# Experts phase: next tile's up-projections, row transposes and output evacuation overlapped across tile boundaries on PE, ScalarE and VectorE

A Trainium2 kernel in raw Bass, reviewed for correctness before it was run.

## The reference

~~~python
import numpy as np
import jax
import jax.numpy as jnp
def _softmax(x, axis=-1):
    return jax.nn.softmax(x, axis=axis)
def _gelu(x):
    return jax.nn.gelu(x, approximate=True)
def _silu(x):
    return jax.nn.silu(x)
def _sigmoid(x):
    return jax.nn.sigmoid(x)
def _layernorm(x, axis=-1, eps=1e-05):
    m = jnp.mean(x, axis=axis, keepdims=True)
    v = jnp.var(x, axis=axis, keepdims=True)
    return (x - m) / jnp.sqrt(v + eps)
def _scatter_add(tgt, idx, src, axis=0):
    return tgt.at[idx].add(src)
def _segment_sum(src, seg, n):
    return jax.ops.segment_sum(src, seg, n)
kernel_name = 'mk_seq_preln_d1_jaxref_r4_7d0c1f'
def setup_inputs(seed: int=0):
    np.random.seed(seed)
    _w = jnp.asarray
    def _L0_attn_setup():
        import jax, jax.numpy as jnp
        import numpy as np
        HEADS, DIM_HEAD, LANDMARKS, PINV_ITERS = (8, 64, 64, 6)
        WQK_DIM = 64
        CONV_K = 33
        def moore_penrose_pinv(x, iters):
            I = jnp.eye(x.shape[-1], dtype=x.dtype)
            abs_x = jnp.abs(x)
            scale = jnp.max(abs_x.sum(-1)) * jnp.max(abs_x.sum(-2))
            z = jnp.swapaxes(x, -1, -2) / scale
            for _ in range(iters):
                xz = x @ z
                z = 0.25 * z @ (13 * I - xz @ (15 * I - xz @ (7 * I - xz)))
            return z
        def nystrom_attention(x, qkv_w, out_w, out_b, conv_w):
            b, n, d = x.shape
            h, dh, m = (HEADS, DIM_HEAD, LANDMARKS)
            scale = dh ** (-0.5)
            qkv = x @ qkv_w
            q, k, v = jnp.split(qkv, 3, axis=-1)
            split = lambda t: t.reshape(b, n, h, dh).transpose(0, 2, 1, 3)
            q, k, v = (split(q) * scale, split(k), split(v))
            l = n // m
            q_l = q.reshape(b, h, m, l, dh).mean(axis=3)
            k_l = k.reshape(b, h, m, l, dh).mean(axis=3)
            attn1 = jax.nn.softmax(jnp.einsum('bhid,bhjd->bhij', q, k_l), axis=-1)
            attn2 = jax.nn.softmax(jnp.einsum('bhid,bhjd->bhij', q_l, k_l), axis=-1)
            attn3 = jax.nn.softmax(jnp.einsum('bhid,bhjd->bhij', q_l, k), axis=-1)
            attn2_inv = moore_penrose_pinv(attn2, PINV_ITERS)
            out = attn1 @ (attn2_inv @ (attn3 @ v))
            pad = CONV_K // 2
            res = jax.lax.conv_general_dilated(v, conv_w, window_strides=(1, 1), padding=((pad, pad), (0, 0)), dimension_numbers=('NCHW', 'OIHW', 'NCHW'), feature_group_count=h)
            out = out + res
            out = out.transpose(0, 2, 1, 3).reshape(b, n, h * dh)
            return out @ out_w + out_b
        def _reference_tuple_inner(dense, adj_rows, adj_cols, adj_vals, wq, wk, wv_w, wv_b, qkv_w, out_w, out_b, conv_w):
            b, n, d = dense.shape
            xg = nystrom_attention(dense, qkv_w, out_w, out_b, conv_w)
            enc = xg[0] + dense
            q = enc @ wq
            k = enc @ wk
            scores = jnp.einsum('bid,bjd->bij', q, k) / jnp.sqrt(jnp.float32(WQK_DIM))
            data = scores[0]
            contrib = adj_vals * data[adj_rows, adj_cols]
            A_raw = jax.ops.segment_sum(contrib, adj_rows, num_segments=n)
            alpha = jax.nn.softmax(A_raw)
            value = dense @ wv_w + wv_b
            xl = alpha[:, None] * value
            wei = jax.nn.sigmoid(-xl)
            sw = wei * wei
            xo = xl * 2 * sw + 2 * enc * (1 - sw)
            return (xo, A_raw)
        key = jax.random.key(seed)
        ks = jax.random.split(key, 12)
        n, d, E = (2048, 256, 32768)
        inner = HEADS * DIM_HEAD
        s = lambda fan: (1.0 / np.sqrt(fan)).astype(np.float32) if isinstance(fan, np.ndarray) else np.float32(1.0 / np.sqrt(fan))
        return {'dense': jax.random.normal(ks[0], (1, n, d), jnp.float32), 'adj_rows': jax.random.randint(ks[1], (E,), 0, n), 'adj_cols': jax.random.randint(ks[2], (E,), 0, n), 'adj_vals': jax.random.uniform(ks[3], (E,), jnp.float32), 'wq': jax.random.normal(ks[4], (d, WQK_DIM), jnp.float32) * s(d), 'wk': jax.random.normal(ks[5], (d, WQK_DIM), jnp.float32) * s(d), 'wv_w': jax.random.normal(ks[6], (d, d), jnp.float32) * s(d), 'wv_b': jnp.zeros((d,), jnp.float32), 'qkv_w': jax.random.normal(ks[7], (d, 3 * inner), jnp.float32) * s(d), 'out_w': jax.random.normal(ks[8], (inner, d), jnp.float32) * s(inner), 'out_b': jnp.zeros((d,), jnp.float32), 'conv_w': jax.random.normal(ks[9], (HEADS, 1, CONV_K, 1), jnp.float32) * s(CONV_K)}
    _L0_attn_in = _L0_attn_setup()
    def _L0_ffn_setup():
        import jax, jax.numpy as jnp
        import numpy as np
        NUM_EXPERTS = 8
        TOP_K = 2
        FIXED_IDX = 0
        D_MODEL = 256
        D_FF = 1024
        B, S = (4, 512)
        def _route(flat_x, Wr):
            logits = flat_x @ Wr.T
            probs = jax.nn.softmax(logits.astype(jnp.float32), axis=-1).astype(flat_x.dtype)
            fixed_probs = probs[:, FIXED_IDX:FIXED_IDX + 1]
            remaining = probs[:, 1:]
            other_probs, other_local = jax.lax.top_k(remaining, TOP_K - 1)
            other_idx = other_local + 1
            topk_idx = jnp.concatenate([jnp.full((flat_x.shape[0], 1), FIXED_IDX, dtype=jnp.int32), other_idx], axis=1)
            topk_probs = jnp.concatenate([fixed_probs, other_probs], axis=1)
            topk_probs = topk_probs / jnp.clip(topk_probs.sum(axis=-1, keepdims=True), 1e-09)
            gates = jnp.sum(jax.nn.one_hot(topk_idx, NUM_EXPERTS, dtype=topk_probs.dtype) * topk_probs[..., None], axis=1)
            return gates
        key = jax.random.key(seed)
        ks = jax.random.split(key, 5)
        scale_r = 1.0 / np.sqrt(D_MODEL)
        return {'x': jax.random.normal(ks[0], (B, S, D_MODEL), dtype=jnp.float32), 'Wr': jax.random.normal(ks[1], (NUM_EXPERTS, D_MODEL), dtype=jnp.float32) * scale_r, 'W1': jax.random.normal(ks[2], (NUM_EXPERTS, D_FF, D_MODEL), dtype=jnp.float32) * scale_r, 'W2': jax.random.normal(ks[3], (NUM_EXPERTS, D_MODEL, D_FF), dtype=jnp.float32) * (1.0 / np.sqrt(D_FF)), 'W3': jax.random.normal(ks[4], (NUM_EXPERTS, D_FF, D_MODEL), dtype=jnp.float32) * scale_r}
    _L0_ffn_in = _L0_ffn_setup()
    _d = {'L0_attn_dense': _L0_attn_in['dense'], 'L0_attn_adj_rows': _L0_attn_in['adj_rows'], 'L0_attn_adj_cols': _L0_attn_in['adj_cols'], 'L0_attn_adj_vals': _L0_attn_in['adj_vals'], 'L0_attn_wq': _L0_attn_in['wq'], 'L0_attn_wk': _L0_attn_in['wk'], 'L0_attn_wv_w': _L0_attn_in['wv_w'], 'L0_attn_wv_b': _L0_attn_in['wv_b'], 'L0_attn_qkv_w': _L0_attn_in['qkv_w'], 'L0_attn_out_w': _L0_attn_in['out_w'], 'L0_attn_out_b': _L0_attn_in['out_b'], 'L0_attn_conv_w': _L0_attn_in['conv_w'], 'L0_ffn_Wr': _L0_ffn_in['Wr'], 'L0_ffn_W1': _L0_ffn_in['W1'], 'L0_ffn_W2': _L0_ffn_in['W2'], 'L0_ffn_W3': _L0_ffn_in['W3']}
    _x0 = _d['L0_attn_dense']
    _d['L0_attn_dense'] = jax.random.normal(jax.random.fold_in(jax.random.key(seed), 1), (4, 1024, 256), dtype=_x0.dtype)
    del _x0
    return _d
def reference(L0_attn_dense, L0_attn_adj_rows, L0_attn_adj_cols, L0_attn_adj_vals, L0_attn_wq, L0_attn_wk, L0_attn_wv_w, L0_attn_wv_b, L0_attn_qkv_w, L0_attn_out_w, L0_attn_out_b, L0_attn_conv_w, L0_ffn_Wr, L0_ffn_W1, L0_ffn_W2, L0_ffn_W3):
    def _L0_attn_ref(dense, adj_rows, adj_cols, adj_vals, wq, wk, wv_w, wv_b, qkv_w, out_w, out_b, conv_w):
        import jax, jax.numpy as jnp
        import numpy as np
        HEADS, DIM_HEAD, LANDMARKS, PINV_ITERS = (8, 64, 64, 6)
        WQK_DIM = 64
        CONV_K = 33
        def moore_penrose_pinv(x, iters):
            I = jnp.eye(x.shape[-1], dtype=x.dtype)
            abs_x = jnp.abs(x)
            scale = jnp.max(abs_x.sum(-1)) * jnp.max(abs_x.sum(-2))
            z = jnp.swapaxes(x, -1, -2) / scale
            for _ in range(iters):
                xz = x @ z
                z = 0.25 * z @ (13 * I - xz @ (15 * I - xz @ (7 * I - xz)))
            return z
        def nystrom_attention(x, qkv_w, out_w, out_b, conv_w):
            b, n, d = x.shape
            h, dh, m = (HEADS, DIM_HEAD, LANDMARKS)
            scale = dh ** (-0.5)
            qkv = x @ qkv_w
            q, k, v = jnp.split(qkv, 3, axis=-1)
            split = lambda t: t.reshape(b, n, h, dh).transpose(0, 2, 1, 3)
            q, k, v = (split(q) * scale, split(k), split(v))
            l = n // m
            q_l = q.reshape(b, h, m, l, dh).mean(axis=3)
            k_l = k.reshape(b, h, m, l, dh).mean(axis=3)
            attn1 = jax.nn.softmax(jnp.einsum('bhid,bhjd->bhij', q, k_l), axis=-1)
            attn2 = jax.nn.softmax(jnp.einsum('bhid,bhjd->bhij', q_l, k_l), axis=-1)
            attn3 = jax.nn.softmax(jnp.einsum('bhid,bhjd->bhij', q_l, k), axis=-1)
            attn2_inv = moore_penrose_pinv(attn2, PINV_ITERS)
            out = attn1 @ (attn2_inv @ (attn3 @ v))
            pad = CONV_K // 2
            res = jax.lax.conv_general_dilated(v, conv_w, window_strides=(1, 1), padding=((pad, pad), (0, 0)), dimension_numbers=('NCHW', 'OIHW', 'NCHW'), feature_group_count=h)
            out = out + res
            out = out.transpose(0, 2, 1, 3).reshape(b, n, h * dh)
            return out @ out_w + out_b
        def _reference_tuple_inner(dense, adj_rows, adj_cols, adj_vals, wq, wk, wv_w, wv_b, qkv_w, out_w, out_b, conv_w):
            b, n, d = dense.shape
            xg = nystrom_attention(dense, qkv_w, out_w, out_b, conv_w)
            enc = xg[0] + dense
            q = enc @ wq
            k = enc @ wk
            scores = jnp.einsum('bid,bjd->bij', q, k) / jnp.sqrt(jnp.float32(WQK_DIM))
            data = scores[0]
            contrib = adj_vals * data[adj_rows, adj_cols]
            A_raw = jax.ops.segment_sum(contrib, adj_rows, num_segments=n)
            alpha = jax.nn.softmax(A_raw)
            value = dense @ wv_w + wv_b
            xl = alpha[:, None] * value
            wei = jax.nn.sigmoid(-xl)
            sw = wei * wei
            xo = xl * 2 * sw + 2 * enc * (1 - sw)
            return (xo, A_raw)
        return _reference_tuple_inner(dense, adj_rows, adj_cols, adj_vals, wq, wk, wv_w, wv_b, qkv_w, out_w, out_b, conv_w)[0]
    def _L0_ffn_ref(x, Wr, W1, W2, W3):
        import jax, jax.numpy as jnp
        import numpy as np
        NUM_EXPERTS = 8
        TOP_K = 2
        FIXED_IDX = 0
        D_MODEL = 256
        D_FF = 1024
        B, S = (4, 512)
        def _route(flat_x, Wr):
            logits = flat_x @ Wr.T
            probs = jax.nn.softmax(logits.astype(jnp.float32), axis=-1).astype(flat_x.dtype)
            fixed_probs = probs[:, FIXED_IDX:FIXED_IDX + 1]
            remaining = probs[:, 1:]
            other_probs, other_local = jax.lax.top_k(remaining, TOP_K - 1)
            other_idx = other_local + 1
            topk_idx = jnp.concatenate([jnp.full((flat_x.shape[0], 1), FIXED_IDX, dtype=jnp.int32), other_idx], axis=1)
            topk_probs = jnp.concatenate([fixed_probs, other_probs], axis=1)
            topk_probs = topk_probs / jnp.clip(topk_probs.sum(axis=-1, keepdims=True), 1e-09)
            gates = jnp.sum(jax.nn.one_hot(topk_idx, NUM_EXPERTS, dtype=topk_probs.dtype) * topk_probs[..., None], axis=1)
            return gates
        batch, seq, d_model = x.shape
        flat_x = x.reshape(batch * seq, d_model)
        gates = _route(flat_x, Wr)
        out = jnp.zeros_like(flat_x)
        for e in range(NUM_EXPERTS):
            h = jax.nn.silu(flat_x @ W1[e].T) * (flat_x @ W3[e].T)
            out = out + gates[:, e:e + 1] * (h @ W2[e].T)
        return out.reshape(batch, seq, d_model)
    x = L0_attn_dense
    x = x + _L0_attn_ref(_layernorm(x, axis=-1), L0_attn_adj_rows, L0_attn_adj_cols, L0_attn_adj_vals, L0_attn_wq, L0_attn_wk, L0_attn_wv_w, L0_attn_wv_b, L0_attn_qkv_w, L0_attn_out_w, L0_attn_out_b, L0_attn_conv_w)
    x = x + _L0_ffn_ref(_layernorm(x, axis=-1), L0_ffn_Wr, L0_ffn_W1, L0_ffn_W2, L0_ffn_W3)
    return x
_drawn_inputs = setup_inputs
def setup_inputs(seed=0):
    import zlib
    import numpy as np
    out = dict(_drawn_inputs(seed))
    spreads = {'L0_attn_wv_b': (0.0, 2.0), 'L0_attn_out_b': (0.0, 0.1)}
    factors = {'L0_attn_adj_vals': 5.854, 'L0_attn_wq': 7.445, 'L0_attn_wk': 8.0, 'L0_attn_wv_w': 8.0}
    for name, (base, spread) in spreads.items():
        noise = np.random.default_rng([zlib.crc32(name.encode()), seed]).standard_normal(out[name].shape)
        drawn = base * np.exp(spread * noise) if base else spread * noise
        out[name] = jnp.asarray(drawn.astype(out[name].dtype))
    for name, factor in factors.items():
        out[name] = (out[name] * factor).astype(out[name].dtype)
    return out
~~~

## The kernel before

This version passed the check below.

Parts that the change does not touch are left out, as marked.

~~~python
import numpy as np
import concourse.bass as bass
from concourse import mybir
from contextlib import ExitStack
F32 = mybir.dt.float32
F32R = mybir.dt.float32r
I32 = mybir.dt.int32
ACT = mybir.ActivationFunctionType
ALU = mybir.AluOpType
AX = mybir.AxisListType
P = 128
B, N, D = 4, 1024, 256
TOK = B * N
NT = TOK // P
NT0 = N // P
KD = D // P
H, DH, LM = 8, 64, 64
HP = H // 2
PER_LM = N // LM
ITERS = 6
TAPS = 33
PAD = TAPS // 2
WIN = P - 2 * PAD
NWIN = -(-N // WIN)
XT0W = (NWIN - 1) * WIN + P
EDGES = 32768
EC = EDGES // P
EPS = 1e-5
E_, FF = 8, 1024
NCH = FF // P
TS = 256
NRT = (TOK + (E_ - 1) * (TS - 1)) // TS
SLOTS = NRT * TS
# ... lines 34 to 46 left out
def attention(nc, t, dense, w):
    X, XN, VAL, XT0, XG, PS = t["X"], t["XN"], t["VAL"], t["XT0"], t["XG"], t["PS"]
    IDENT = t["IDENT"]
    held = []
    with ExitStack() as ctx:
        def sb(name, shape, dt=F32):
            return ctx.enter_context(nc.sbuf_tensor(name, shape, dt))
        def sem(name):
            held.append(nc.alloc_semaphore(name))
            return held[-1]
        WQK = sb("WQK", [P, KD, 2 * H * DH])
        WQT = sb("WQT", [P, HP, D])
        WKT = sb("WKT", [P, HP, D])
        WV = sb("WV", [P, KD, H * DH])
        WO = sb("WO", [P, HP, D])
        OB = sb("OB", [P, D])
        BAND = sb("BAND", [P, H, WIN])
        HALF1 = sb("HALF1", [P, P])
        EYE = sb("EYE", [P, LM])
        ST = sb("ST", [P, NT, 6])
        MV = sb("MV", [P, NT, 2])
        STD = sb("STD", [P, NT])
        RSTD = sb("RSTD", [P, NT])
        XLT = sb("XLT", [P, KD, B * LM])
        QL = sb("QL", [P, HP, B * LM])
        KL = sb("KL", [P, HP, B * LM])
        MQ = sb("MQ", [P, KD, H * LM])
        MK = sb("MK", [P, KD, H * LM])
        A2 = sb("A2", [P, B * HP, LM])
        R2 = sb("R2", [P, 3, B * HP])
        PAIRMX = sb("PAIRMX", [P, 2])
        ALLMX = sb("ALLMX", [P, 2])
        RSC = sb("RSC", [P, 2])
        A0T = sb("A0T", [P, HP, LM])
        Z = sb("Z", [P, HP, LM])
        ZT = sb("ZT", [P, HP, LM])
        XZT = sb("XZT", [P, HP, LM])
        POLY = sb("POLY", [P, HP, LM])
# ... lines 85 to 89 left out
        AT = sb("AT", [P, HP, N])
        BT = KL[:].rearrange("p c n -> p (c n)").rearrange("p (k n) -> p k n", k=KD)
        VW = MK
        RT = VAL[:, NT // 2:NT, :].rearrange("p t d -> p (t d)").rearrange("p (c n) -> p c n", c=HP)
        DV = sb("DV", [P, HP, DH])
        ETS = sb("ETS", [P, HP, LM])
        G = QL
# ... lines 97 to 118 left out
        NSTEP = 4 * ITERS
        S1_AT = {s: s for s in range(NT0)}
        AT_AT = {s + 2: s for s in range(NT0)}
        S3_AT = {2 * c: c for c in range(HP)}
        PT_AT = {2 * c + 2 + h: (c, h) for c in range(HP) for h in range(2)}
        VW_AT = {11 + i: i for i in range(NWIN)}
        CV_AT = {12 + i: i for i in range(NWIN)}
        BT_AT = {16 + i: i for i in range(4)}
# ... lines 127 to 171 left out
        def _(dve):
# ... lines 173 to 251 left out
            for s in range(NSTEP):
# ... lines 253 to 264 left out
                if s in S3_AT:
                    c = S3_AT[s]
                    dve.wait_ge(s3_done, c + 1)
                    dve.tensor_reduce(R3[:, 0, c:c + 1], PS[:, 4:6, :].rearrange("p b n -> p (b n)"), AX.X,
                                      ALU.max, negate=True).then_inc(s3_max, 1)
                if s - 1 in VW_AT:
                    i = VW_AT[s - 1]
# ... lines 272 to 291 left out
        def _(act):
# ... lines 293 to 312 left out
            for i, dst in enumerate((MK, MQ)):
                act.wait_ge(fold_done, i + 1)
                for k in range(KD):
                    act.activation(dst[:, k, :].rearrange("p (c r j) -> p r c j", c=HP, r=2),
                                   PS[:, 4 + 2 * k:6 + 2 * k, 0:HP * LM].rearrange("p r (c j) -> p r c j", c=HP),
                                   ACT.Copy, scale=DH ** -0.5 if i else 1.0).then_inc(fold_ready, 1)
            for s in range(NSTEP):
                ph, pv = s % 4, bank(1)[:, 0:HP * LM].rearrange("p (c j) -> p c j", j=LM)
# ... lines 321 to 539 left out
GC = 32
NG = EC // GC
R32 = 32
def adjacency(nc, t, rows, cols, vals, wq, wk, wvw, wvb, scores):
    X, XN, VAL, XT0, XG, PS = t["X"], t["XN"], t["VAL"], t["XT0"], t["XG"], t["PS"]
    IDENT, AL, NAL = t["IDENT"], t["AL"], t["NAL"]
    held = []
    with ExitStack() as ctx:
        def sb(name, shape, dt=F32):
            return ctx.enter_context(nc.sbuf_tensor(name, shape, dt))
        def sem(name):
            held.append(nc.alloc_semaphore(name))
            return held[-1]
        WQ = sb("WQ", [P, KD, DH])
        WK = sb("WK", [P, KD, DH])
        WVW = sb("WVW", [P, KD, D])
        WVB = sb("WVB", [P, D])
        ROWS = sb("ROWS", [P, EC], I32)
        COLS = sb("COLS", [P, EC], I32)
        VALS = sb("VALS", [P, EC])
        IDX = sb("IDX", [P, EC], I32)
        RHI = sb("RHI", [P, EC])
        RLO = sb("RLO", [P, EC])
        TMPI = sb("TMPI", [P, 2, EC], I32)
        IOTA = sb("IOTA", [P, R32])
        SEL = sb("SEL", [R32, 4, NT0])
        ZERO = sb("ZERO", [P, R32])
        STG = sb("STG", [P, 2, GC], I32)
        GOT = sb("GOT", [P, 2, GC])
        OHH = sb("OHH", [P, 2, GC, R32])
        OHL = sb("OHL", [P, 2, GC, R32])
        E0T = sb("E0T", [P, KD, N])
        QT = sb("QT", [DH, N])
        KT = sb("KT", [DH, N])
        SC = sb("SC", [P, 2, N])
        XTV = sb("XTV", [P, 2, KD, 2 * P])
        AS = sb("AS", [R32, R32])
        AP_ = sb("AP_", [P, NT0])
        RED = sb("RED", [P, 6])
# ... lines 579 to 605 left out
        def _(pool):
            pool.iota(IOTA[:], pattern=[[1, R32]], base=0, channel_multiplier=0,
                      allow_small_or_imprecise_dtypes=True).then_inc(consts, 1)
            pool.memset(ZERO[:], 0.0).then_inc(consts, 1)
            pool.memset(SEL[:], 0.0).then_inc(sel_set, 1)
# ... lines 611 to 631 left out
        def _(dve):
            mine = Mine(dve, vchain)
            for q in range(4):
                dve.tensor_tensor(XN[:, 2 * q:2 * q + 2, :], XN[:, 2 * q:2 * q + 2, :], XG[:, 2 * q:2 * q + 2, :],
                                  ALU.add).then_inc(enc_ready, 1)
            dve.wait_ge(w_in["rows"], 16)
            dve.wait_ge(w_in["cols"], 16)
            mine.did(dve.tensor_scalar(TMPI[:, 0, :], ROWS[:], N - 1, None, ALU.min))
# ... lines 640 to 724 left out
        def _(pe):
# ... lines 726 to 784 left out
            with pe.Fori(0, NG // 2) as i:
                for u in range(2):
# ... lines 787 to 789 left out
                    last.then_inc(oh_used, 1)
            mm(sums, ZERO[:], ZERO[:], start=False, stop=True).then_inc(a_done, 1)
            pe.wait_ge(as_ready, 1)
            pe.wait_ge(sel_set, 2)
# ... lines 794 to 798 left out
NB = B
NGRP = NT // NB
SUB = TS // P
NSUB = NRT * SUB
ROUTED = E_ - 1
def group(ap, i):
    return ap[:].rearrange("p (b i) d -> p i b d", b=NB)[:, i]
def routing(nc, t, wrt, xh_rows, slots):
    X, XN, VAL, XHH, XHL, PS = t["X"], t["XN"], t["VAL"], t["XHH"], t["XHL"], t["PS"]
    IDENT, AL, NAL, G0, TEX = t["IDENT"], t["AL"], t["NAL"], t["G0"], t["TEX"]
    held = []
    with ExitStack() as ctx:
        def sb(name, shape, dt=F32):
            return ctx.enter_context(nc.sbuf_tensor(name, shape, dt))
        def sem(name):
            held.append(nc.alloc_semaphore(name))
            return held[-1]
        SG = sb("SG", [P, 2, NB * D])
        M = sb("M", [P, 2, NB * D])
        ST = sb("ST2", [P, NT, 6])
        MV = sb("MV2", [P, NT, 2])
        STD = sb("STD2", [P, NT])
        RSTD = sb("RSTD2", [P, NT])
        WR = sb("WR", [P, KD, E_])
        WRH = sb("WRH", [P, KD, E_], F32R)
        WRL = sb("WRL", [P, KD, E_], F32R)
        LG = sb("LG", [P, NT, E_])
        R = sb("RR", [P, 6, NT])
        OH = sb("OH", [P, NT, ROUTED])
        CAND = sb("CAND", [P, NT, ROUTED])
        CNT = sb("CNT", [P, ROUTED, NT])
        CUM = sb("CUM", [P, ROUTED, NT])
        END = sb("END", [P, 4, ROUTED + 1])
        MANY = sb("MANY", [P, ROUTED, TOK // TS])
        MI = sb("MI", [P, TOK // TS])
        TI = sb("TI", [1, NRT])
        TC = sb("TC", [1, NRT, ROUTED])
        TE = sb("TE", [1, NRT])
        RANK = sb("RANK", [P, ROUTED])
        ONES = sb("ONES", [P, P])
        TRI = sb("TRI", [P, P])
        SLOT = sb("SLOT", [P, NT])
        SI = sb("SI", [P, 4, NT], I32)
        META = sb("META", [P, NT, 2])
        INIT = sb("INIT", [P, NSUB, 2])
# ... lines 844 to 855 left out
        def _(sp):
# ... lines 857 to 861 left out
            for i in range(NGRP):
                sp.wait_ge(xh_ready, NB * (i + 1))
                sp.dma_start(xv[i], group(VAL, i)).then_inc(rows_out, 16)
            sp.wait_ge(rows_out, 16 * NGRP)
        @block.gpsimd
        def _(pool):
            pool.iota(META[:].bitcast(I32).rearrange("p (i b) o -> p i b o", b=NB)[:, :, :, 0],
                      pattern=[[P, NGRP], [N, NB]], base=0, channel_multiplier=1).then_inc(meta_set, 1)
            pool.memset(INIT[:, :, 1], 0.0).then_inc(meta_set, 1)
            pool.iota(INIT[:].bitcast(I32)[:, :, 0], pattern=[[0, NSUB]], base=TOK, channel_multiplier=0)\
                .then_inc(meta_set, 1)
            pool.memset(ONES[:], 1.0).then_inc(consts, 1)
            pool.iota(MI[:], pattern=[[TS, TOK // TS]], base=0, channel_multiplier=0,
                      allow_small_or_imprecise_dtypes=True).then_inc(consts, 1)
            pool.iota(TI[:], pattern=[[1, NRT]], base=0, channel_multiplier=0,
                      allow_small_or_imprecise_dtypes=True).then_inc(consts, 1)
            pool.iota(RANK[:], pattern=[[-1, ROUTED]], base=ROUTED + 1, channel_multiplier=0,
                      allow_small_or_imprecise_dtypes=True).then_inc(consts, 1)
            pool.memset(TRI[:], 1.0).then_inc(tri_set, 1)
            pool.wait_ge(tri_set, 1)
# ... lines 882 to 890 left out
        def _(dve):
# ... lines 892 to 927 left out
            low(NGRP - 1)
            dve.wait_ge(lg_ready, NGRP)
            full = [P, NT, E_]
            mine.step(dve.tensor_reduce(R[:, 0, :], LG[:], AX.X, ALU.max))
# ... lines 932 to 982 left out
            mine.did(dve.tensor_scalar(SI[:, 2, :], SI[:, 0, :], TS - 1, SUB.bit_length() - 1,
                                       ALU.bitwise_and, ALU.logical_shift_right))
            mine.step(dve.tensor_scalar(SI[:, 3, :], SI[:, 0, :], SUB - 1, None, ALU.bitwise_and))
            mine.step(dve.tensor_tensor(SI[:, 1, :], SI[:, 1, :], SI[:, 3, :], ALU.add))
            dve.scalar_tensor_tensor(out=SI[:, 3, :], in0=SI[:, 2, :], scalar=float(NSUB), in1=SI[:, 1, :],
                                     op0=ALU.mult, op1=ALU.add).then_inc(addr_ready, 1)
        @block.scalar
        def _(act):
            for i in range(NGRP):
                if i >= 2:
                    act.wait_ge(m_ready, i - 1)
                act.activation(SG[:, i % 2, :].rearrange("p (b d) -> p b d", b=NB), group(VAL, i), ACT.Sigmoid,
                               scale=NAL[:, i:i + 1]).then_inc(sigm, 1)
                act.wait_ge(sigm, i + 1)
# ... lines 997 to 999 left out
            def logits(i):
                act.wait_ge(lg_done, i + 1)
                act.activation(LG[:, NB * i:NB * i + NB, :], bank(4 + i % 2)[:, 0:NB * E_]
                               .rearrange("p (b e) -> p b e", e=E_), ACT.Copy).then_inc(lg_ready, 1)
            for i in range(NGRP):
                act.wait_ge(tr_done, i + 1)
                act.activation(XHH[:, i].rearrange("p k n -> p (k n)"),
                               PS[:, 2 * (i % 2):2 * (i % 2) + 2, :].rearrange("p b n -> p (b n)"), ACT.Copy)\
                    .then_inc(hi_ready, 1)
                if i:
                    logits(i - 1)
            logits(NGRP - 1)
            act.wait_ge(mx_off, 1)
            act.activation(LG[:], LG[:], ACT.Exp).then_inc(ex_ready, 1)
        @block.tensor
        def _(pe):
            mm = pe.matmul
            pe.wait_ge(wr_split, 1)
            def logits(i):
                pe.wait_ge(lo_ready, i + 1)
                if i >= 2:
                    pe.wait_ge(lg_ready, i - 1)
                for b in range(NB):
                    n = 0
                    for left in (XHH, XHL):
# ... lines 1025 to 1029 left out
                last.then_inc(lg_done, 1)
            for i in range(NGRP):
                pe.wait_ge(xh_ready, NB * (i + 1))
                if i >= 2:
                    pe.wait_ge(lo_ready, i - 1)
                for k in range(KD):
                    for b in range(NB):
                        last = pe.transpose(bank(2 * (i % 2) + k)[:, P * b:P * b + P],
                                            VAL[:, 8 * b + i, k * P:k * P + P], IDENT[:])
                last.then_inc(tr_done, 1)
                if i:
                    logits(i - 1)
            logits(NGRP - 1)
            pe.wait_ge(oh_ready, 1)
            pe.wait_ge(tri_set, 2)
            pe.wait_ge(consts, 4)
            for b, left in ((6, TRI), (7, ONES)):
                last = mm(bank(b)[:, 0:NT * ROUTED], left[:], OH[:].rearrange("p t e -> p (t e)"),
                          start=True, stop=True)
            last.then_inc(pre_done, 1)
    nc.clear_and_free_semaphores(held)
    nc.all_engine_barrier()
CW = 2 * D + D
RING = 4
AHEAD = (2, 5)
AHEAD_LOW = (2, 4)
SH = NGRP * NCH
def experts(nc, t, wpack, xh_rows, acc, slots, out):
    X, XN, VAL, XHH, XHL, PS = t["X"], t["XN"], t["VAL"], t["XHH"], t["XHL"], t["PS"]
    IDENT, G0, TEX = t["IDENT"], t["G0"], t["TEX"]
    held = []
    with ExitStack() as ctx:
        def sb(name, shape, dt=F32):
            return ctx.enter_context(nc.sbuf_tensor(name, shape, dt))
        def sem(name):
            held.append(nc.alloc_semaphore(name))
            return held[-1]
        xn, val = XN[:].rearrange("p t d -> p (t d)"), VAL[:].rearrange("p t d -> p (t d)")
        WB = [xn[:, 0:NCH * CW], val[:, 0:NCH * CW]]
        left = NCH * CW
        HF = xn[:, left:left + 1024].rearrange("p (u n) -> p u n", u=2)
        OUTR = xn[:, left + 1024:left + 2048].rearrange("p (u s d) -> p u s d", u=2, s=SUB)
        XR = val[:, left:left + 1024].rearrange("p (u s d) -> p u s d", u=2, s=SUB)
        AC = val[:, left + 1024:left + 2048].rearrange("p (u s d) -> p u s d", u=2, s=SUB)
        WSH = sb("WSH", [P, RING, CW], F32R)
        WSL = sb("WSL", [P, RING, CW], F32R)
        HH = sb("HH", [P, RING, 512], F32R)
        HL = sb("HL", [P, RING, 512], F32R)
        XTH, XTL = (x[:, 0].rearrange("p k (u n) -> p u k n", u=2) for x in (XHH, XHL))
        ws_slots = [[W[:, i, :] for i in range(RING)] +
                    [x[:, 1 + i].rearrange("p k n -> p (k n)")[:, 0:CW] for i in range(RING)]
                    for W, x in ((WSH, XHH), (WSL, XHL))]
        ws = lambda part, c, routed: ws_slots[part][c if routed else c % RING]
        SGT = sb("SGT", [P, 2, 512])
        TB = sb("TB", [P, NSUB, 2])
        TG = sb("TG", [P, NSUB], I32)
        STC = sb("STC", [P, 2, SUB], I32)
        STR = sb("STR", [P, 2, SUB], I32)
        GT = sb("GT", [P, 2, SUB])
        raw_in = [sem("raw_in0"), sem("raw_in1")]
        wh_ready, wl_ready = sem("wh_ready"), sem("wl_ready")
        up_done, silu_ready, h_ready = sem("up_done"), sem("silu_ready"), sem("h_ready")
        hh_ready, hl_ready, down_done = sem("hh_ready"), sem("hl_ready"), sem("down_done")
        y_done, y_read, acc_out = sem("y_done"), sem("y_read"), sem("acc_out")
        tb_in, tg_ready, gt_ready = sem("tb_in"), sem("tg_ready"), sem("gt_ready")
        staged, going = sem("staged_d"), sem("going_d")
        x_got, a_got = [sem("x_got0"), sem("x_got1")], [sem("a_got0"), sem("a_got1")]
        o_put = [sem("o_put0"), sem("o_put1")]
        tr_done, xh_done, xl_done = sem("tr_done_d"), sem("xh_done"), sem("xl_done")
        bank = lambda b: PS[:, b, :]
        block = ctx.enter_context(nc.Block())
        @block.sync
        def _(sp):
            sp.dma_start(WB[0], wpack[0:P, :]).then_inc(raw_in[0], 16)
            sp.dma_start(TB[:].rearrange("p s o -> p (s o)"), slots.rearrange("(p s) o -> p (s o)", p=P))\
                .then_inc(tb_in, 16)
            def load(tile, slot, wait):
                if wait is not None:
                    sp.wait_ge(wh_ready, wait)
                    sp.wait_ge(wl_ready, wait)
                expert = sp.value_load(TEX[0:1, bass.ds(tile, 1)], min_val=1, max_val=E_ - 1)
                sp.dma_start(WB[slot], wpack[bass.ds(expert * P, P), :]).then_inc(raw_in[slot], 16)
            load(0, 1, None)
            av = acc.rearrange("(b i p) d -> i p b d", b=NB, p=P)
            for i in range(NGRP):
                sp.wait_ge(y_read, i + 2)
                sp.dma_start(av[i], group(X, i)).then_inc(acc_out, 16)
            with sp.Fori(0, NRT // 2 - 1) as i:
                load(2 * i + 1, 0, SH + 16 * i)
                load(2 * i + 2, 1, SH + 8 + 16 * i)
            load(NRT - 1, 0, SH + 8 * (NRT - 2))
        @block.gpsimd
        def _(pool):
            def ready(semaphore, value):
                pool.wait_ge(semaphore, value)
                pool.sem_inc(going, 1)
            def fetch(tile, u, k):
                if k:
                    ready(tr_done, tile)
                pool.tensor_copy(STC[:, u, :], TG[:, bass.ds(tile * SUB, SUB)]).then_inc(staged, 1)
                ready(staged, 2 * tile if k else 1)
                for s in range(SUB):
                    pool.indirect_dma_start(XR[:, u, s, :], None, xh_rows,
                                            bass.IndirectOffsetOnAxis(ap=STC[:, u, s:s + 1], axis=0))\
                        .then_inc(x_got[u], 16)
            def finish(tile, u, k, more=True, first=False):
                if more:
                    fetch(tile + 1, 1 - u, True)
                for s in range(SUB):
                    pool.indirect_dma_start(AC[:, u, s, :], None, acc,
                                            bass.IndirectOffsetOnAxis(ap=STC[:, u, s:s + 1], axis=0))\
                        .then_inc(a_got[u], 16)
                if not first:
                    ready(o_put[u], 32 * k)
                pool.tensor_copy(STR[:, u, :], TB[:].bitcast(I32)[:, bass.ds(tile * SUB, SUB), 0]).then_inc(staged, 1)
                ready(staged, 2 * tile + (3 if more else 2))
                ready(y_read, NGRP + 2 + tile)
                for s in range(SUB):
                    pool.indirect_dma_start(out, bass.IndirectOffsetOnAxis(ap=STR[:, u, s:s + 1], axis=0),
                                            OUTR[:, u, s, :], None, bounds_check=TOK - 1, oob_is_err=False)\
                        .then_inc(o_put[u], 16)
            pool.sem_inc(tr_done, 1)
            pool.wait_ge(tg_ready, 1)
            fetch(0, 0, False)
            pool.wait_ge(acc_out, 16 * NGRP)
            finish(0, 0, 0, first=True)
            finish(1, 1, 0, first=True)
            with pool.Fori(1, NRT // 2 - 1) as i:
                finish(2 * i, 0, i)
                finish(2 * i + 1, 1, i)
            finish(NRT - 2, 0, NRT // 2 - 1)
            finish(NRT - 1, 1, NRT // 2 - 1, more=False)
            for u in range(2):
                pool.wait_ge(o_put[u], 16 * NRT)
        @block.scalar
        def _(act):
            def split(n, c, slot, routed, raw=None, strict=False):
                if raw is not None:
                    act.wait_ge(raw_in[slot], raw)
                act.wait_ge(down_done, n + 1 if strict or not routed else n + (1 - RING))
                act.activation(ws(0, c, routed), WB[slot][:, CW * c:CW * c + CW], ACT.Copy).then_inc(wh_ready, 1)
            def tile(n0, width, slot, follows, routed=True, then_routed=True):
                ahead = AHEAD[routed]
                for c in range(NCH):
                    act.wait_ge(up_done, n0 + (c + 1))
                    act.wait_ge(h_ready, n0 + (c + 1))
                    act.activation(SGT[:, c % 2, 0:width], bank(2 * (c % 2))[:, 0:width], ACT.Silu)\
                        .then_inc(silu_ready, 1)
                    act.wait_ge(h_ready, n0 + (c + 3))
                    act.wait_ge(down_done, n0 + (c + 1))
                    act.activation(HH[:, c % RING, 0:width], HF[:, c % 2, 0:width], ACT.Copy).then_inc(hh_ready, 1)
                    if c + ahead < NCH:
                        split(n0 + (c + ahead), c + ahead, slot, routed)
                    elif follows:
                        split(n0 + (c + ahead), c + ahead - NCH, follows[0], then_routed,
                              follows[1] if c + ahead == NCH else None, strict=not routed)
            def rows(t_, u):
                act.wait_ge(tr_done, t_ + 2)
                act.wait_ge(up_done, SH + 8 * t_ - 8)
                act.activation(XTH[:, u], bank(6 + u).rearrange("p (k n) -> p k n", k=KD), ACT.Copy).then_inc(xh_done, 1)
            act.sem_inc(hh_ready, 2)
            for c in range(AHEAD[0]):
                split(c, c, 0, False, 16 if c == 0 else None)
            with act.Fori(0, NGRP - 1) as i:
                tile(8 * i, 512, 0, (0, 16), routed=False, then_routed=False)
            tile(SH - NCH, 512, 0, (1, 16), routed=False)
            rows(0, 0)
            for c in range(AHEAD[0], AHEAD[1]):
                split(SH + c, c, 1, True, strict=c < RING)
            with act.Fori(0, NRT // 2 - 1) as i:
                tile(SH + 16 * i, TS, 1, (0, 16 * i + 32))
                rows(2 * i + 1, 1)
                tile(SH + 8 + 16 * i, TS, 0, (1, 16 * i + 32))
                rows(2 * i + 2, 0)
            tile(SH + 8 * (NRT - 2), TS, 1, (0, 16 * (NRT // 2) + 16))
            rows(NRT - 1, 1)
            tile(SH + 8 * (NRT - 1), TS, 0, None)
        @block.vector
        def _(dve):
            def split(n, c, slot, routed):
                dve.wait_ge(wh_ready, n + 1)
                dve.tensor_tensor(ws(1, c, routed), WB[slot][:, CW * c:CW * c + CW],
                                  ws(0, c, routed).bitcast(F32), ALU.subtract).then_inc(wl_ready, 1)
            def tile(n0, width, slot, follows, routed=True, then_routed=True):
                ahead = AHEAD_LOW[routed]
                for c in range(NCH):
                    dve.wait_ge(silu_ready, n0 + (c + 1))
                    dve.wait_ge(hh_ready, n0 + (c + 1))
                    dve.tensor_tensor(HF[:, c % 2, 0:width], SGT[:, c % 2, 0:width],
                                      bank(2 * (c % 2) + 1)[:, 0:width], ALU.mult).then_inc(h_ready, 1)
                    dve.wait_ge(hh_ready, n0 + (c + 3))
                    dve.tensor_tensor(HL[:, c % RING, 0:width], HF[:, c % 2, 0:width],
                                      HH[:, c % RING, 0:width].bitcast(F32), ALU.subtract).then_inc(hl_ready, 1)
                    if c + ahead < NCH:
                        split(n0 + (c + ahead), c + ahead, slot, routed)
                    elif follows is not None:
                        split(n0 + (c + ahead), c + ahead - NCH, follows, then_routed)
            def shared_out(i):
                dve.wait_ge(y_done, i + 1)
                for b in range(NB):
                    xt = X[:, bass.ds(8 * b + i, 1), :].rearrange("p o d -> p (o d)")
                    last = dve.scalar_tensor_tensor(out=xt, in0=bank(4 + b // 2)[:, D * (b % 2):D * (b % 2) + D],
                                                    scalar=G0[:, bass.ds(NB * i + b, 1)], in1=xt,
                                                    op0=ALU.mult, op1=ALU.add)
                last.then_inc(y_read, 1)
            def rows(t_, u):
                dve.wait_ge(xh_done, t_ + 1)
                dve.tensor_tensor(XTL[:, u], bank(6 + u).rearrange("p (k n) -> p k n", k=KD),
                                  XTH[:, u].bitcast(F32), ALU.subtract)\
                    .then_inc(xl_done, 1)
            def routed_out(t_, u, k, first=False):
                if not first:
                    dve.wait_ge(o_put[u], 32 * k)
                dve.tensor_copy(GT[:, u, :], TB[:, bass.ds(SUB * t_, SUB), 1]).then_inc(gt_ready, 1)
                dve.wait_ge(gt_ready, t_ + 1)
                dve.wait_ge(a_got[u], 32 * k + 32)
                dve.wait_ge(y_done, NGRP + 1 + t_)
                for s in range(SUB):
                    last = dve.scalar_tensor_tensor(out=OUTR[:, u, s, :], in0=bank(4 + u)[:, D * s:D * s + D],
                                                    scalar=GT[:, u, s:s + 1], in1=AC[:, u, s, :],
                                                    op0=ALU.mult, op1=ALU.add)
                last.then_inc(y_read, 1)
            dve.sem_inc(h_ready, 2)
            dve.sem_inc(y_read, 1)
            dve.wait_ge(tb_in, 16)
            dve.tensor_scalar(TG[:], TB[:].bitcast(I32)[:, :, 0], TOK - 1, None, ALU.min).then_inc(tg_ready, 1)
            for c in range(AHEAD_LOW[0]):
                split(c, c, 0, False)
            with dve.Fori(0, NGRP - 1) as i:
                tile(8 * i, 512, 0, 0, routed=False, then_routed=False)
                shared_out(i)
            tile(SH - NCH, 512, 0, 1, routed=False)
            rows(0, 0)
            shared_out(NGRP - 1)
            for c in range(AHEAD_LOW[0], AHEAD_LOW[1]):
                split(SH + c, c, 1, True)
            def pair(i, first=False):
                tile(SH + 16 * i, TS, 1, 0)
                rows(2 * i + 1, 1)
                routed_out(2 * i, 0, i, first)
                tile(SH + 8 + 16 * i, TS, 0, 1)
                rows(2 * i + 2, 0)
                routed_out(2 * i + 1, 1, i, first)
            pair(0, first=True)
            with dve.Fori(1, NRT // 2 - 1) as i:
                pair(i)
            tile(SH + 8 * (NRT - 2), TS, 1, 0)
            rows(NRT - 1, 1)
            routed_out(NRT - 2, 0, NRT // 2 - 1)
            tile(SH + 8 * (NRT - 1), TS, 0, None)
            routed_out(NRT - 1, 1, NRT // 2 - 1)
        @block.tensor
        def _(pe):
            def mm(*a, **k):
                return pe.matmul(*a, skip_group_check=True, **k)
            def three(ps, left, right, start, stop):
                ops = [(lh, r) for (lh, ll), (rh, rl) in zip(left, right) for r in (rh, rl)]
                ops += [(ll, rh) for (lh, ll), (rh, rl) in zip(left, right)]
                for n, (l, r) in enumerate(ops):
                    last = mm(ps, l, r, start=start and n == 0, stop=stop and n == len(ops) - 1)
                return last
            def up(n, c, xs, width, routed):
                pe.wait_ge(wl_ready, n + 1)
                pe.wait_ge(h_ready, n + 1)
                for half_ in range(2):
                    o = D * half_
                    w_ = [tuple(ws(part, c, routed)[:, o + P * k:o + P * k + P] for part in range(2))
                          for k in range(KD)]
                    last = three(bank(2 * (c % 2) + half_)[:, 0:width], w_, xs, True, True)
                last.then_inc(up_done, 1)
            def down(n, c, y, subs, routed):
                pe.wait_ge(hl_ready, n + 1)
                for s in range(subs):
                    hs = [tuple(h[:, c % RING, P * s:P * s + P] for h in (HH, HL))]
                    w_ = [tuple(ws(part, c, routed)[:, 2 * D:3 * D] for part in range(2))]
                    last = three(bank(y + s // 2)[:, D * (s % 2):D * (s % 2) + D], hs, w_,
                                 c == 0 and s % 2 == 0, c == NCH - 1)
                last.then_inc(down_done, 1)
                return last
            def rows(t_, u, k):
                pe.wait_ge(x_got[u], 32 * k + 32)
                if not isinstance(t_, int) or t_ >= 2:
                    pe.wait_ge(xl_done, t_ - 1)
                for k_ in range(KD):
                    for s in range(SUB):
                        last = pe.transpose(bank(6 + u)[:, TS * k_ + P * s:TS * k_ + P * s + P],
                                            XR[:, u, s, P * k_:P * k_ + P], IDENT[:])
                last.then_inc(tr_done, 1)
            def tile(n0, xs, width, y, subs, read, nxt, routed=True):
                up(n0, 0, xs, width, routed)
                up(n0 + 1, 1, xs, width, routed)
                for c in range(NCH):
                    if c + 2 < NCH:
                        up(n0 + (c + 2), c + 2, xs, width, routed)
                    if c == 0:
                        pe.wait_ge(y_read, read)
                    last = down(n0 + c, c, y, subs, routed)
                    if c == 4 and nxt:
                        rows(*nxt)
                pe.wait_ge(down_done, n0 + (NCH + RING))
                pe.sem_inc(y_done, 1)
            pe.sem_inc(down_done, RING)
            shared_x = lambda i: [tuple(x[:, bass.ds(i, 1), k, :].rearrange("p o n -> p (o n)")
                                        for x in (XHH, XHL)) for k in range(KD)]
            routed_x = lambda u: [tuple(x[:, u, k, :] for x in (XTH, XTL)) for k in range(KD)]
            with pe.Fori(0, NGRP - 1) as i:
                tile(8 * i, shared_x(i), 512, 4, NB, i + 1, None, routed=False)
            tile(SH - NCH, shared_x(NGRP - 1), 512, 4, NB, NGRP, (0, 0, 0), routed=False)
            def routed(t_, u, nxt):
                pe.wait_ge(xl_done, t_ + 1)
                tile(SH + 8 * t_, routed_x(u), TS, 4 + u, SUB, NGRP + 1 + t_, nxt)
            routed(0, 0, (1, 1, 0))
            with pe.Fori(0, NRT // 2 - 1) as i:
                routed(2 * i + 1, 1, (2 * i + 2, 0, i + 1))
                routed(2 * i + 2, 0, (2 * i + 3, 1, i + 1))
            routed(NRT - 1, 1, None)
    nc.clear_and_free_semaphores(held)
    nc.all_engine_barrier()
def program(nc, dense, wqk, wqt, wkt, wv, wo, ob, convp, rows, cols, vals, wq, wk, wvw, wvb, wrt, wpack, out):
    scores = nc.dram_tensor("scores", (N, N), F32, kind="Internal").ap()
    xh_rows = nc.dram_tensor("xh_rows", (TOK, D), F32, kind="Internal").ap()
    acc = nc.dram_tensor("acc", (TOK, D), F32, kind="Internal").ap()
    slots = nc.dram_tensor("slots", (SLOTS, 2), F32, kind="Internal").ap()
    with ExitStack() as whole:
        def sb(name, shape, dt=F32, ctx=whole):
            return ctx.enter_context(nc.sbuf_tensor(name, shape, dt))
        t = {
            "X": sb("X", [P, NT, D]), "XN": sb("XN", [P, NT, D]), "VAL": sb("VAL", [P, NT, D]),
            "IDENT": sb("IDENT", [P, P]), "AL": sb("AL", [P, NT0]), "NAL": sb("NAL", [P, NT0]),
            "G0": sb("G0", [P, NT]), "TEX": sb("TEX", [1, NRT], I32),
            "PS": whole.enter_context(nc.psum_tensor("PS", [P, 8, 512], F32)),
        }
        with ExitStack() as first:
            t["XT0"] = sb("XT0", [P, KD, XT0W], ctx=first)
            t["XG"] = sb("XG", [P, NT0, D], ctx=first)
            attention(nc, t, dense, {"wqk": wqk, "wqt": wqt, "wkt": wkt, "wv": wv, "wo": wo, "ob": ob, "convp": convp})
            adjacency(nc, t, rows, cols, vals, wq, wk, wvw, wvb, scores)
        t["XHH"] = sb("XHH", [P, NGRP, KD, 512], F32R)
        t["XHL"] = sb("XHL", [P, NGRP, KD, 512], F32R)
        routing(nc, t, wrt, xh_rows, slots)
        experts(nc, t, wpack, xh_rows, acc, slots, out)
def kernel(**inputs):
    import concourse.bacc as bacc
    from concourse.bass_utils import run_bass_kernel_spmd as run
    a = {k.replace("L0_", ""): np.asarray(v) for k, v in inputs.items()}
    qkv = a["attn_qkv_w"]
    convp = np.zeros((H, 2 * P), np.float32)
    convp[:, WIN - 1:WIN - 1 + TAPS] = a["attn_conv_w"][:, 0, :, 0]
    up = [a[n].reshape(E_, NCH, P, KD, P).transpose(0, 4, 1, 3, 2) for n in ("ffn_W1", "ffn_W3")]
    dn = a["ffn_W2"].reshape(E_, D, NCH, P).transpose(0, 3, 2, 1)
    wpack = np.concatenate([u.reshape(E_, P, NCH, D) for u in up] + [dn], axis=3)
    arrays = {
        "dense": a["attn_dense"].reshape(TOK, D),
        "wqk": qkv[:, :2 * H * DH], "wqt": qkv[:, :H * DH].T, "wkt": qkv[:, H * DH:2 * H * DH].T,
        "wv": qkv[:, 2 * H * DH:], "wo": a["attn_out_w"], "ob": a["attn_out_b"], "convp": convp,
        "rows": a["attn_adj_rows"], "cols": a["attn_adj_cols"], "vals": a["attn_adj_vals"],
        "wq": a["attn_wq"], "wk": a["attn_wk"], "wvw": a["attn_wv_w"], "wvb": a["attn_wv_b"],
        "wrt": a["ffn_Wr"].T, "wpack": wpack.reshape(E_ * P, NCH * CW),
    }
    arrays = {"in_" + k: np.ascontiguousarray(v) for k, v in arrays.items()}
    nc = bacc.Bacc("TRN2", target_bir_lowering=False, num_devices=1)
    args = [nc.dram_tensor(k, v.shape, mybir.dt.from_np(v.dtype), kind="ExternalInput").ap()
            for k, v in arrays.items()]
    out = nc.dram_tensor("out", (TOK, D), F32, kind="ExternalOutput").ap()
# ... lines 1394 to 1397 left out
~~~

## The change

The change removes the bubble between tiles in the expert feed-forward phase. The tensor engine now issues the next tile's first two up-projections inside the current tile's last two steps, and it transposes the next token rows one step earlier. ScalarE and VectorE split those rows inside the tile loop, and VectorE drains a finished tile's output after step 0 of the following tile. The `y_done` semaphore goes away in favour of waiting on `down_done`, and the `y_read` wait is relaxed so that the two routed output banks really alternate.

~~~diff
--- before.py
+++ after.py
@@ -1089,9 +1089,9 @@
         raw_in = [sem("raw_in0"), sem("raw_in1")]
         wh_ready, wl_ready = sem("wh_ready"), sem("wl_ready")
         up_done, silu_ready, h_ready = sem("up_done"), sem("silu_ready"), sem("h_ready")
         hh_ready, hl_ready, down_done = sem("hh_ready"), sem("hl_ready"), sem("down_done")
-        y_done, y_read, acc_out = sem("y_done"), sem("y_read"), sem("acc_out")
+        y_read, acc_out = sem("y_read"), sem("acc_out")
         tb_in, tg_ready, gt_ready = sem("tb_in"), sem("tg_ready"), sem("gt_ready")
         staged, going = sem("staged_d"), sem("going_d")
         x_got, a_got = [sem("x_got0"), sem("x_got1")], [sem("a_got0"), sem("a_got1")]
         o_put = [sem("o_put0"), sem("o_put1")]
@@ -1167,9 +1167,9 @@
                 if raw is not None:
                     act.wait_ge(raw_in[slot], raw)
                 act.wait_ge(down_done, n + 1 if strict or not routed else n + (1 - RING))
                 act.activation(ws(0, c, routed), WB[slot][:, CW * c:CW * c + CW], ACT.Copy).then_inc(wh_ready, 1)
-            def tile(n0, width, slot, follows, routed=True, then_routed=True):
+            def tile(n0, width, slot, follows, routed=True, then_routed=True, next_rows=None):
                 ahead = AHEAD[routed]
                 for c in range(NCH):
                     act.wait_ge(up_done, n0 + (c + 1))
                     act.wait_ge(h_ready, n0 + (c + 1))
@@ -1182,8 +1182,10 @@
                         split(n0 + (c + ahead), c + ahead, slot, routed)
                     elif follows:
                         split(n0 + (c + ahead), c + ahead - NCH, follows[0], then_routed,
                               follows[1] if c + ahead == NCH else None, strict=not routed)
+                    if c == 4 and next_rows:
+                        rows(*next_rows)
             def rows(t_, u):
                 act.wait_ge(tr_done, t_ + 2)
                 act.wait_ge(up_done, SH + 8 * t_ - 8)
                 act.activation(XTH[:, u], bank(6 + u).rearrange("p (k n) -> p k n", k=KD), ACT.Copy).then_inc(xh_done, 1)
@@ -1191,27 +1193,23 @@
             for c in range(AHEAD[0]):
                 split(c, c, 0, False, 16 if c == 0 else None)
             with act.Fori(0, NGRP - 1) as i:
                 tile(8 * i, 512, 0, (0, 16), routed=False, then_routed=False)
-            tile(SH - NCH, 512, 0, (1, 16), routed=False)
-            rows(0, 0)
+            tile(SH - NCH, 512, 0, (1, 16), routed=False, next_rows=(0, 0))
             for c in range(AHEAD[0], AHEAD[1]):
                 split(SH + c, c, 1, True, strict=c < RING)
             with act.Fori(0, NRT // 2 - 1) as i:
-                tile(SH + 16 * i, TS, 1, (0, 16 * i + 32))
-                rows(2 * i + 1, 1)
-                tile(SH + 8 + 16 * i, TS, 0, (1, 16 * i + 32))
-                rows(2 * i + 2, 0)
-            tile(SH + 8 * (NRT - 2), TS, 1, (0, 16 * (NRT // 2) + 16))
-            rows(NRT - 1, 1)
+                tile(SH + 16 * i, TS, 1, (0, 16 * i + 32), next_rows=(2 * i + 1, 1))
+                tile(SH + 8 + 16 * i, TS, 0, (1, 16 * i + 32), next_rows=(2 * i + 2, 0))
+            tile(SH + 8 * (NRT - 2), TS, 1, (0, 16 * (NRT // 2) + 16), next_rows=(NRT - 1, 1))
             tile(SH + 8 * (NRT - 1), TS, 0, None)
         @block.vector
         def _(dve):
             def split(n, c, slot, routed):
                 dve.wait_ge(wh_ready, n + 1)
                 dve.tensor_tensor(ws(1, c, routed), WB[slot][:, CW * c:CW * c + CW],
                                   ws(0, c, routed).bitcast(F32), ALU.subtract).then_inc(wl_ready, 1)
-            def tile(n0, width, slot, follows, routed=True, then_routed=True):
+            def tile(n0, width, slot, follows, routed=True, then_routed=True, last_out=None, next_rows=None):
                 ahead = AHEAD_LOW[routed]
                 for c in range(NCH):
                     dve.wait_ge(silu_ready, n0 + (c + 1))
                     dve.wait_ge(hh_ready, n0 + (c + 1))
@@ -1223,10 +1221,14 @@
                     if c + ahead < NCH:
                         split(n0 + (c + ahead), c + ahead, slot, routed)
                     elif follows is not None:
                         split(n0 + (c + ahead), c + ahead - NCH, follows, then_routed)
+                    if c == 0 and last_out:
+                        last_out()
+                    if c == 5 and next_rows:
+                        rows(*next_rows)
             def shared_out(i):
-                dve.wait_ge(y_done, i + 1)
+                dve.wait_ge(down_done, 8 * i + (NCH + RING))
                 for b in range(NB):
                     xt = X[:, bass.ds(8 * b + i, 1), :].rearrange("p o d -> p (o d)")
                     last = dve.scalar_tensor_tensor(out=xt, in0=bank(4 + b // 2)[:, D * (b % 2):D * (b % 2) + D],
                                                     scalar=G0[:, bass.ds(NB * i + b, 1)], in1=xt,
@@ -1242,9 +1244,9 @@
                     dve.wait_ge(o_put[u], 32 * k)
                 dve.tensor_copy(GT[:, u, :], TB[:, bass.ds(SUB * t_, SUB), 1]).then_inc(gt_ready, 1)
                 dve.wait_ge(gt_ready, t_ + 1)
                 dve.wait_ge(a_got[u], 32 * k + 32)
-                dve.wait_ge(y_done, NGRP + 1 + t_)
+                dve.wait_ge(down_done, SH + 8 * t_ + (NCH + RING))
                 for s in range(SUB):
                     last = dve.scalar_tensor_tensor(out=OUTR[:, u, s, :], in0=bank(4 + u)[:, D * s:D * s + D],
                                                     scalar=GT[:, u, s:s + 1], in1=AC[:, u, s, :],
                                                     op0=ALU.mult, op1=ALU.add)
@@ -1254,30 +1256,24 @@
             dve.wait_ge(tb_in, 16)
             dve.tensor_scalar(TG[:], TB[:].bitcast(I32)[:, :, 0], TOK - 1, None, ALU.min).then_inc(tg_ready, 1)
             for c in range(AHEAD_LOW[0]):
                 split(c, c, 0, False)
-            with dve.Fori(0, NGRP - 1) as i:
-                tile(8 * i, 512, 0, 0, routed=False, then_routed=False)
-                shared_out(i)
-            tile(SH - NCH, 512, 0, 1, routed=False)
-            rows(0, 0)
-            shared_out(NGRP - 1)
+            tile(0, 512, 0, 0, routed=False, then_routed=False)
+            with dve.Fori(1, NGRP - 1) as i:
+                tile(8 * i, 512, 0, 0, routed=False, then_routed=False, last_out=lambda: shared_out(i - 1))
+            tile(SH - NCH, 512, 0, 1, routed=False, last_out=lambda: shared_out(NGRP - 2), next_rows=(0, 0))
             for c in range(AHEAD_LOW[0], AHEAD_LOW[1]):
                 split(SH + c, c, 1, True)
-            def pair(i, first=False):
-                tile(SH + 16 * i, TS, 1, 0)
-                rows(2 * i + 1, 1)
-                routed_out(2 * i, 0, i, first)
-                tile(SH + 8 + 16 * i, TS, 0, 1)
-                rows(2 * i + 2, 0)
-                routed_out(2 * i + 1, 1, i, first)
-            pair(0, first=True)
-            with dve.Fori(1, NRT // 2 - 1) as i:
-                pair(i)
-            tile(SH + 8 * (NRT - 2), TS, 1, 0)
-            rows(NRT - 1, 1)
-            routed_out(NRT - 2, 0, NRT // 2 - 1)
-            tile(SH + 8 * (NRT - 1), TS, 0, None)
+            def pair(i, before, first=False):
+                tile(SH + 16 * i, TS, 1, 0, last_out=before, next_rows=(2 * i + 1, 1))
+                tile(SH + 8 + 16 * i, TS, 0, 1, last_out=lambda: routed_out(2 * i, 0, i, first), next_rows=(2 * i + 2, 0))
+            pair(0, lambda: shared_out(NGRP - 1), first=True)
+            pair(1, lambda: routed_out(1, 1, 0, first=True))
+            with dve.Fori(2, NRT // 2 - 1) as i:
+                pair(i, lambda: routed_out(2 * i - 1, 1, i - 1))
+            tile(SH + 8 * (NRT - 2), TS, 1, 0, last_out=lambda: routed_out(NRT - 3, 1, NRT // 2 - 2),
+                 next_rows=(NRT - 1, 1))
+            tile(SH + 8 * (NRT - 1), TS, 0, None, last_out=lambda: routed_out(NRT - 2, 0, NRT // 2 - 1))
             routed_out(NRT - 1, 1, NRT // 2 - 1)
         @block.tensor
         def _(pe):
             def mm(*a, **k):
@@ -1314,36 +1310,39 @@
                     for s in range(SUB):
                         last = pe.transpose(bank(6 + u)[:, TS * k_ + P * s:TS * k_ + P * s + P],
                                             XR[:, u, s, P * k_:P * k_ + P], IDENT[:])
                 last.then_inc(tr_done, 1)
-            def tile(n0, xs, width, y, subs, read, nxt, routed=True):
-                up(n0, 0, xs, width, routed)
-                up(n0 + 1, 1, xs, width, routed)
+            def tile(n0, xs, width, y, subs, read, next_x, next_rows=None, routed=True):
                 for c in range(NCH):
                     if c + 2 < NCH:
                         up(n0 + (c + 2), c + 2, xs, width, routed)
+                    elif next_x:
+                        if c + 2 == NCH and next_x[3] is not None:
+                            pe.wait_ge(xl_done, next_x[3])
+                        up(n0 + (c + 2), c + 2 - NCH, *next_x[:3])
                     if c == 0:
                         pe.wait_ge(y_read, read)
-                    last = down(n0 + c, c, y, subs, routed)
-                    if c == 4 and nxt:
-                        rows(*nxt)
-                pe.wait_ge(down_done, n0 + (NCH + RING))
-                pe.sem_inc(y_done, 1)
+                    down(n0 + c, c, y, subs, routed)
+                    if c == 3 and next_rows:
+                        rows(*next_rows)
             pe.sem_inc(down_done, RING)
             shared_x = lambda i: [tuple(x[:, bass.ds(i, 1), k, :].rearrange("p o n -> p (o n)")
                                         for x in (XHH, XHL)) for k in range(KD)]
             routed_x = lambda u: [tuple(x[:, u, k, :] for x in (XTH, XTL)) for k in range(KD)]
+            for c in range(2):
+                up(c, c, shared_x(0), 512, False)
             with pe.Fori(0, NGRP - 1) as i:
-                tile(8 * i, shared_x(i), 512, 4, NB, i + 1, None, routed=False)
-            tile(SH - NCH, shared_x(NGRP - 1), 512, 4, NB, NGRP, (0, 0, 0), routed=False)
-            def routed(t_, u, nxt):
-                pe.wait_ge(xl_done, t_ + 1)
-                tile(SH + 8 * t_, routed_x(u), TS, 4 + u, SUB, NGRP + 1 + t_, nxt)
-            routed(0, 0, (1, 1, 0))
+                tile(8 * i, shared_x(i), 512, 4, NB, i + 1, (shared_x(i + 1), 512, False, None), routed=False)
+            tile(SH - NCH, shared_x(NGRP - 1), 512, 4, NB, NGRP, (routed_x(0), TS, True, 1), (0, 0, 0), routed=False)
+            def routed(t_, u, k, more=True):
+                read = NGRP + 1 if isinstance(t_, int) and t_ == 0 else NGRP + t_
+                tile(SH + 8 * t_, routed_x(u), TS, 4 + u, SUB, read,
+                     (routed_x(1 - u), TS, True, t_ + 2) if more else None, (t_ + 1, 1 - u, k) if more else None)
+            routed(0, 0, 0)
             with pe.Fori(0, NRT // 2 - 1) as i:
-                routed(2 * i + 1, 1, (2 * i + 2, 0, i + 1))
-                routed(2 * i + 2, 0, (2 * i + 3, 1, i + 1))
-            routed(NRT - 1, 1, None)
+                routed(2 * i + 1, 1, i + 1)
+                routed(2 * i + 2, 0, i + 1)
+            routed(NRT - 1, 1, 0, more=False)
     nc.clear_and_free_semaphores(held)
     nc.all_engine_barrier()
 def program(nc, dense, wqk, wqt, wkt, wv, wo, ob, convp, rows, cols, vals, wq, wk, wvw, wvb, wrt, wpack, out):
     scores = nc.dram_tensor("scores", (N, N), F32, kind="Internal").ap()
~~~

## The check

The check is the build for the chip, then a run in the instruction-level simulator with its race detector on. The run must end, and the outputs must be finite and agree with the reference within bounds. The ways it can end:

A. it passes
B. a data race: two accesses to the same memory (SBUF, PSUM or DRAM) that nothing orders, a PSUM bank conflict among them
C. a semaphore race: a wait that different increments can meet, or an increment or clear that is not ordered with a wait and can change what the wait sees
D. deadlock or hang: instructions wait on each other for ever, whether the build finds the cycle, the simulator stops, or the run times out
E. NaN or inf turns up in an output or on the way
F. wrong values: finite, but they differ from the reference by more than the check allows
G. a read of memory that was never written or still holds another tile's data, or an access out of bounds
H. the build refuses the kernel: no space, an operand or instruction that the hardware rules do not allow, or a check of the builder such as low-precision accumulation
I. the chip stops the program with an error

## The review, before the run

Constants: NRT=22, NGRP=8, NCH=8, SH=64, RING=4, TS=256. Chunks are numbered n = 0..239.

**Up-projection banks 0–3.** `up(n)` waits `h_ready >= n+1`. With the initial 2, that means h(n-2) is done, so SiLU and the multiply have both left the bank. Numbering runs on across tiles and n0 is a multiple of 8, so parity holds. Two ups precede the loop, and each tile issues 2..7 plus the next 0,1. The total is 240 in order.

**Output banks 4/5.** `y_read` starts at 1, reaches 9 after `shared_out(7)` and NGRP+2+t after `routed_out(t)`.
- Shared tile i waits i+1, which is `shared_out(i-1)`.
- Routed tile 0 waits 9.
- Routed tile t≥1 waits NGRP+t. For t=1 that is 9, when bank 5 is drained. For t≥2 it is `routed_out(t-2)`, the last reader of bank 4+u.

The relaxation is exact. The reader waits `down_done >= SH + 8*t_ + (NCH + RING)`, which is every down of that tile plus the initial 4. The last value is 64+168+12=244=4+240.

**Deferred output, deadlock.** VectorE drains tile t-1 after h, HL and the split of step 0 in tile t.
- It needs down(n0-1), which PE issues after up(n0+1). That up needs wl n0+2 (split in the previous tile) and h(n0-1). Both are already done.
- PE then needs up(n0+2) and `y_read`. The split for n0+2 precedes `last_out()`.
- At the shared-to-routed boundary, strict split SH+3 needs down(63). PE reaches it after up(65), whose split needs only down(61). No cycle.

**Rows chain.** PE transposes at c==3, ScalarE copies at c==4, VectorE subtracts at c==5, and PE waits `xl_done` t+2 at c==6.
- PE's `x_got` for tile t+1 comes from `finish(t)`. The pool gets there after `routed_out(t-1)`, which VectorE ran at c==0 of the same tile.
- For tile 0 the pool waits for all `acc_out`, hence `shared_out(7)`, also at c==0.
- ScalarE's split before `rows` needs at most down(n0+1) when routed and down(n0+2) in the last shared tile. PE issues both before its own `rows`.

**XTH/XTL reuse.** `up_done >= SH+8*t_-8` covers the ups of tile t-2, the last readers of that half. For t=0 it is 56. XHH[:,0] was last read by group 0, so it is free. VectorE inherits the order through `xh_done`. Banks 6/7 are guarded by `xl_done >= t_-1`.

**Weight slots.** Shared splits wait for down(n-4) and routed ones for down(n-8). The first four routed chunks are strict. Slots 4..7 lie over XHH[:,1..4], whose readers are long done.

**HH, HL, HF, SGT.** Waits are unchanged and global in n.

**Trip coverage.** `shared_out` runs 0..5 in the loop `Fori(1, 7)`, then 6, then 7 in `pair(0)`. `routed_out` runs 0, 1, 2, then 3..18 in `Fori(2, 10)`, then 19, 20, 21. The k values are 9, 10, 10 at the end, and `first=True` falls on 0 and 1 only.

**Pool and SP.** `STC`, `XR`, `AC`, `OUTR` keep their guards. SP's load of tile 1 now follows a later `shared_out(7)`, but VectorE's step 0 does not need that load.

**Removed PE wait.** PE no longer waits for its own downs. Nothing relied on this: PSUM rewrites go through `y_read`, `h_ready` or `xl_done`. No `y_done` use remains, and every final semaphore value is awaited.

**Indices and numerics.** `shared_x(i + 1)` reaches 7 of 8 groups. `bass.ds(8 * b + i, 1)` with i-1 starts at 0 when the loop starts at 1. Matmul order inside each output group and the start flags are unchanged, so the arithmetic is the same.

**Least trusted.** The deferred output with the looser `y_read` bound, since PE, VectorE, the pool and SP all meet there. After that, the new subtracted loop values in tile addresses, should the builder dislike them. The counts close on the first.

A 0.83, B 0.05, C 0.02, D 0.04, E 0.005, F 0.02, G 0.01, H 0.02, I 0.005

Forecast: A

## The result

The version passed the check.

## Why

The shown run is one pass of the full version. No variant with a wait removed is shown, so the slips below are reasoned and not run.

**Output banks and the looser bound.** `y_read` starts at 1, is 9 after `shared_out(7)`, and is 10+s after `routed_out(s)`.
- A routed tile t≥1 waits `NGRP + t_`, which is 8+t. That is satisfied by `routed_out(t-2)`, the previous reader of bank 4+u, or by `shared_out(7)` for tile 1.
- Tile 0 needs the special case `NGRP + 1 if isinstance(t_, int) and t_ == 0`. With plain 8, its first down projection could start after `shared_out(6)`, while `shared_out(7)` still had bank 4 to read.

**Reading an output without `y_done`.** The reader now waits `dve.wait_ge(down_done, SH + 8 * t_ + (NCH + RING))`. The initial credit is 4 and a tile adds 8, so the value is met only after all downs of that tile. A bound one lower would let VectorE read while the last down projection was still accumulating.

**Placement of the deferred evacuation.** `if c == 0 and last_out:` comes after the step's split. What matters is how much later the call could come; placed before that split in a shared tile it would close no cycle, since `shared_out` needs only `down(n0-1)`.
- In a shared tile, `down(n0)` on PE waits for the previous tile's `shared_out`. VectorE reaches that call needing only earlier downs and the up of n0, which PE issued in the previous tile.
- Suppose the call moved behind the split of step 2. In code order VectorE's `split(n0+4)` would come first and `shared_out` later. That split waits for ScalarE's, which waits `down_done` n0+5, meaning `down(n0)`. `down(n0)` waits for the `shared_out` behind the split, so the engines would stop.

**Row chain across four engine queues.** PE transposes after step 3, ScalarE copies after step 4, VectorE subtracts after step 5, and PE waits `xl_done` before the up projection it issues at step 6.
- For t≥1 the gather for tile t+1 sits in the pool's `finish(t)`, behind `ready(y_read, NGRP + 2 + tile)` of `finish(t-1)`. It therefore needs `routed_out(t-1)`.
- VectorE makes that call at step 0, ahead of `rows` at step 5. If it came after `rows` in the code, VectorE would wait for `xh_done`, and that chain runs back to the call VectorE had not reached.

**Buffers rewritten earlier than before.** `XTH[:, u]` is written after `act.wait_ge(up_done, SH + 8 * t_ - 8)`, which covers every up projection of tile t-2. Banks 6 and 7 are held by `pe.wait_ge(xl_done, t_ - 1)`. The early up projections are still gated by `h_ready` for banks 0 to 3 and by `wl_ready` for the weights. The chunk number n runs on across tiles, so these bounds need no change at the edges.

**Boundary from shared to routed weights.** Up projection 65 needs its strict split, which needs `down(61)`, and PE issues that two steps earlier. The strict split of SH+3 needs `down(63)`, which PE reaches after up 65. The order contains no cycle.

**Trip coverage.** `shared_out` runs for 0 to 5 in the loop, then 6 and 7. `routed_out` runs for 0, 1, 2, then 3 to 18 in `Fori(2, 10)`, then 19, 20 and 21. Each runs once, with k equal to t//2. A missed trip would leave `y_read` short and stop the pool.

**Not settled.** The pass does not show which waits are slack, whether the version is faster, or how close the outputs came to the bound. One set of routing decisions is not every set, although the tile count is fixed at 22.

## On a chip

The simulator pass does not show timing on a chip or the gain from the overlap. The Trainium skill's PSUM page says that two engines on one bank and quadrant at once raise an error; the code keeps them apart by `y_read`, `silu_ready`, `h_ready`, `xh_done`, `xl_done` and by `up_done`, `tr_done` and `down_done` increments attached to the PE instructions themselves, which that page accepts as completion signals. No chip run is shown.

## The review in hindsight

The review was right. The deciding step was the work on `y_read` and `down_done` with real values: it found that 8+t names `routed_out(t-2)`, that tile 0 is the exception, and that the last wait equals 244. It then walked the deferred evacuation against PE's needs: "It needs down(n0-1), which PE issues after up(n0+1)." What that up needs is done in the previous tile. That closes the shared tiles, where `down(n0)` cannot proceed without the deferred `shared_out`. The trace through the pool's gathers closed the longer cycle.

One sentence is too wide: "every final semaphore value is awaited". In `ready`, `pool.sem_inc(going, 1)` raises `going`, and nothing in `experts` waits on it. The change does not touch that semaphore and the version passes, so the forecast is unaffected.

## What to carry to other kernels

When a consumer's step is moved into the next tile, list for each engine what it must finish before that step, and follow each wait back through the other engines, DMA queues included, to see whether any of them needs the moved step. When a wait is loosened because buffers alternate, write the semaphore value after each increment and name the last reader it proves finished, with the first trips and the change of phase worked out separately. When a relayed semaphore is dropped, check that the new wait value counts any starting credit of the direct one and that the direct one's increment proves the producing instructions complete, as the increment on the last matmul of each `down` does here.
